# A change to a kernel

A Trainium2 kernel in raw Bass. Each change is traced through the code before it is run; then its result is given, and at the end why.

## The inputs

The reference program's inputs, by name, type and shape:

~~~text
x: float32 [3125, 256]
src: int32 [50000]
dst: int32 [50000]
edge_attr_2: float32 [50000, 2]
L0_gnn_W1: float32 [256, 128]
L0_gnn_b1: float32 [128]
L0_gnn_W2: float32 [128, 256]
L0_gnn_b2: float32 [256]
L1_gnn_W_forward: float32 [64, 256]
L1_gnn_W_reverse: float32 [64, 256]
L1_gnn_attn_forward: float32 [1, 4, 64]
L2_gnn_W0: float32 [256, 256]
L2_gnn_al0: float32 [4, 64]
L2_gnn_ar0: float32 [4, 64]
L2_gnn_W1: float32 [256, 256]
L2_gnn_al1: float32 [4, 64]
L2_gnn_ar1: float32 [4, 64]
L2_gnn_W2: float32 [256, 256]
L2_gnn_al2: float32 [4, 64]
L2_gnn_ar2: float32 [4, 64]
L3_gnn_W: float32 [256, 256]
L3_gnn_att_src: float32 [4, 64]
L3_gnn_att_dst: float32 [4, 64]
L3_gnn_bias: float32 [256]
~~~

## The kernel

This version passes the check below. Parts that the changes do not touch are left out, as marked.

~~~python
from contextlib import ExitStack
import concourse.bass as bass
from concourse import mybir
from concourse.alu_op_type import AluOpType as ALU
ACT = mybir.ActivationFunctionType
AX = mybir.AxisListType
F32 = mybir.dt.float32
F16 = mybir.dt.float16
BF16 = mybir.dt.bfloat16
I32 = mybir.dt.int32
U32 = mybir.dt.uint32
RMAX = bass.bass_isa.ReduceOp.max
P = 128
N = 3125
E = 50000
NB = -(-N // P)
NP = NB * P
T = 392
GT = 14
G = T // GT
SLOTS = 4
RING = GT // 2
TC = T // 4
PAD_ROWS = -(-P * T // NP)
TAB = (NP + PAD_ROWS) * NP
ZD = 8
ZW = TAB // P // ZD
H = 4
D = 64
# ... lines 30 to 34 left out
    def __init__(self, sem, n=0):
        self.sem, self.n = sem, n
# ... lines 37 to 45 left out
class Scope:
# ... lines 47 to 59 left out
    def sb(self, name, shape, dt):
        return self.ctx.enter_context(self.nc.sbuf_tensor(f"{self.tag}_{name}", shape, dt))
    def ps(self, name, shape, dt=F32):
        return self.ctx.enter_context(self.nc.psum_tensor(f"{self.tag}_{name}", shape, dt))
    def sem(self, name):
        self.sems.append(self.nc.alloc_semaphore(f"{self.tag}_{name}"))
        return self.sems[-1]
    def pool_dma_sem(self, name):
        return self.nc.alloc_semaphore(f"{self.tag}_{name}")
# ... lines 69 to 74 left out
LG = 16
NLG = 26
TILES = LG * NLG
# ... lines 78 to 81 left out
PLANE = [0, 0, 1, 2, 2, 2, 3, 3, 3]
class Records:
    def __init__(self, nc, ctx):
        self.dram = nc.dram_tensor("records", (P * TILES, 4), F32).ap()
        self.by_matmul = nc.dram_tensor("records_by_matmul", (P, 4 * TILES), F32).ap()
        self.rec = ctx.enter_context(nc.sbuf_tensor("rec", [P, T, 4], F32))
        self.place = ctx.enter_context(nc.sbuf_tensor("place", [P, T], U32))
        self.tile_block = ctx.enter_context(nc.sbuf_tensor("tile_block", [P, TILES], I32))
# ... lines 90 to 92 left out
def scatter_records(pool, records, n):
    for t in range(records.next, min(records.next + n, SCATTERED)):
        pool.indirect_dma_start(out=records.dram, out_offset=bass.IndirectOffsetOnAxis(records.place[:, t:t + 1], 0),
                                in_=records.rec[:, t, :], in_offset=None).then_inc(records.scattered, 16)
    records.next = min(records.next + n, SCATTERED)
NG = 5
BG = NB // NG
def normalise(nc, tag, x, h, records=None):
    with ExitStack() as ctx:
        s = Scope(nc, ctx, tag)
        stats = s.sb("stats", [P, NB, 6], F32)
        mv = s.sb("mv", [P, NB, 2], F32)
        sd = s.sb("sd", [P, NB], F32)
        rstd = s.sb("rstd", [P, NB], F32)
        shift = s.sb("shift", [P, NB], F32)
        eps = s.sb("eps", [P, 1], F32)
        eps_set, stats_ready, mv_ready = s.sem("eps_set"), s.sem("stats_ready"), s.sem("mv_ready")
        sd_ready, rstd_ready, shift_ready, h_done = (s.sem(n) for n in ("sd_ready", "rstd_ready", "shift_ready", "h_done"))
# ... lines 111 to 118 left out
        def _(dve):
            dve.memset(eps[:], 1e-5).then_inc(eps_set, 1)
            for g in range(NG + 1):
                if g < NG:
                    for b in range(g * BG, (g + 1) * BG):
                        dve.bn_stats(stats[:, b, :], x[:, b, :]).then_inc(stats_ready, 1)
                    dve.wait_ge(stats_ready, (g + 1) * BG)
                    for b in range(g * BG, (g + 1) * BG):
                        dve.bn_aggr(mv[:, b, :], stats[:, b, :]).then_inc(mv_ready, 1)
                if g >= 1:
                    at = group(g - 1)
                    dve.wait_ge(sd_ready, g)
                    dve.reciprocal(rstd[:, at], sd[:, at]).then_inc(rstd_ready, 1)
                    dve.wait_ge(rstd_ready, g)
                    dve.scalar_tensor_tensor(shift[:, at], mv[:, at, 0], -1.0, rstd[:, at], ALU.mult, ALU.mult).then_inc(shift_ready, 1)
        @block.scalar
        def _(act):
            act.wait_ge(eps_set, 1)
            for g in range(NG + 1):
                if g < NG:
                    act.wait_ge(mv_ready, (g + 1) * BG)
                    act.activation(sd[:, group(g)], mv[:, group(g), 1], ACT.Sqrt, bias=eps[:, 0:1]).then_inc(sd_ready, 1)
                if g >= 1:
                    act.wait_ge(shift_ready, g)
                    for b in range((g - 1) * BG, g * BG):
                        act.activation(h[:, b, :], x[:, b, :], ACT.Relu, bias=shift[:, b:b + 1],
                                       scale=rstd[:, b:b + 1]).then_inc(h_done, 1)
            act.wait_ge(h_done, NB)
UN = 4
def project(nc, tag, h, kk, weights, width, out, ident, stacked=None, loaded=None, shared=None,
            added=False, biased=None, records=None):
    full = width + (2 * H if shared is not None else 0)
    with ExitStack() as ctx:
# ... lines 152 to 156 left out
        turned = s.sb("turned", [P, UN, kk * P], F32)
# ... lines 158 to 162 left out
        turn_ready, turn_copied, made, taken = (s.sem(n) for n in (
# ... lines 164 to 176 left out
        def _(pool):
            if biased:
                pool.wait_ge(bias_in, 16)
                for g in range(NG):
                    rows = biased[0][:, g * BG:(g + 1) * BG, :]
                    pool.tensor_tensor(rows, rows, bias_all[:].to_broadcast([P, BG, 256]), ALU.add).then_inc(bias_added, 1)
                pool.wait_ge(bias_added, NG)
# ... lines 184 to 186 left out
        def _(pe):
            if stacked:
                pe.wait_ge(w_in, 48)
                for k in range(kk):
                    last = pe.transpose(ps_o[:, 0, k * P:(k + 1) * P], raw[:, k * P:(k + 1) * P], ident[:])
                last.then_inc(w_turned, 1)
            for n in range(NB + 2):
                if n < NB:
                    if n >= UN:
                        pe.wait_ge(turn_copied, n - UN + 1)
                    for k in range(kk):
                        last = pe.transpose(ps_t[:, n % UN, k * P:(k + 1) * P], h[:, n, k * P:(k + 1) * P], ident[:])
                    last.then_inc(turn_ready, 1)
# ... lines 200 to 204 left out
                if n >= 2:
                    b = n - 2
                    pe.wait_ge(turn_copied, b + 1)
                    if b >= UN:
                        pe.wait_ge(taken, b - UN + 1)
                    for k in range(kk):
                        last = pe.matmul(ps_o[:, b % UN, 0:full], turned[:, b % UN, k * P:(k + 1) * P], w[:, k, :],
                                         start=(k == 0), stop=(k == kk - 1))
                    last.then_inc(made, 1)
        @block.scalar
        def _(act):
            for n in range(NB):
                act.wait_ge(turn_ready, n + 1)
                if n >= UN:
                    act.wait_ge(made, n - UN + 1)
                act.copy(turned[:, n % UN, :], ps_t[:, n % UN, 0:kk * P]).then_inc(turn_copied, 1)
        @block.vector
        def _(dve):
            if stacked:
# ... lines 224 to 227 left out
                for k in range(2):
                    dve.tensor_tensor(products[:, k].rearrange("p c (h d) -> p c h d", h=H),
                                      w[:, :, k * D:(k + 1) * D].rearrange("p c (o d) -> p c o d", o=1).to_broadcast(by_head),
                                      vectors[:, 0, :].rearrange("p (o h d) -> p o h d", o=1, h=H).to_broadcast(by_head),
                                      ALU.mult).then_inc(w_multiplied, 1)
# ... lines 233 to 237 left out
            for n in range(NB):
                dve.wait_ge(made, n + 1)
                if added:
                    dve.wait_ge(bias_added, n // BG + 1)
                    dve.tensor_tensor(out[:, n, 0:full], out[:, n, 0:full], ps_o[:, n % UN, 0:full], ALU.add).then_inc(taken, 1)
                else:
                    dve.tensor_copy(out[:, n, 0:full], ps_o[:, n % UN, 0:full]).then_inc(taken, 1)
            dve.wait_ge(taken, NB)
def adjacency(nc, src, dst, attr, table, table_zero, zeros, room, room2, key_rows, ident, dinv, records, nodes, nodes_loaded):
    with ExitStack() as ctx:
# ... lines 248 to 254 left out
        after = s.sb("after", [P, P], BF16)
# ... lines 256 to 269 left out
        nothing = s.sb("nothing", [P, TILES], BF16)
# ... lines 271 to 274 left out
        ps_deg = s.ps("ps_deg", [P, 512])
        ps_c = s.ps("ps_c", [P, 2, 512])
        ps = [ps_c[:, u % 2, u // 2 * 64:u // 2 * 64 + 2 * GT] for u in range(SLOTS)]
        ps_s = s.ps("ps_s", [P, 4, 512])
        ps_t = ps_s[:, 0, :].rearrange("p (c q) -> p c q", c=4)
        ps_r = ps_s[:, 1:3, :]
        at = s.sb("at", [P, T, 2], F32)
        empty = s.sb("empty", [P, TILES], F32)
        of_block = room[:].rearrange("p b f -> p (b f)").bitcast(F16)[:, 0:NB * T].rearrange("p (b t) -> p b t", b=NB)
        upto = zeros[:, 0:NB * T]
        some = s.sb("some", [P, BG, T], F32)
        partial = s.sb("partial", [P, T], F32)
        place_f = s.sb("place_f", [P, T], F32)
        place_i, slot, tile = (room[:].rearrange("p b f -> p (b f)").bitcast(I32)[:, NB * 256 - (k + 1) * T:NB * 256 - k * T] for k in range(3))
        held = s.sb("held", [P, NB], F16)
        held_f = s.sb("held_f", [P, NB], F32)
        total_i = s.sb("total_i", [P, NB], I32)
        tiles = s.sb("tiles", [P, NB], F32)
        before = s.sb("before", [P, NB], F32)
        ends_t = s.sb("ends_t", [NB, 1], F32)
        tile_i = s.sb("tile_i", [P, TILES], I32)
# ... lines 296 to 302 stand in the diff
        number16 = s.sb("number16", [P, P], F16)
        tile16 = s.sb("tile16", [P, TILES], F16)
        room16, zeros16 = room[:].rearrange("p b f -> p (b f)").bitcast(BF16), zeros[:].bitcast(BF16)
        ONE = SORT * VALUES * P
# ... lines 307 to 309 left out
        ordered = room[:].rearrange("p b f -> p (b f)")[:, 0:4 * TILES]
        spot_ready, tile_ready, weighted_ready, sort_used, ordered_ready, ordered_out = (s.sem(n) for n in (
            "spot_ready", "tile_ready", "weighted_ready", "sort_used", "ordered_ready", "ordered_out"))
        attr_in, empty_set, empty_out, step_s, held_ready, held_summed, ends_ready, ends_turned, beyond_ready, beyond_summed, ranked = (
            s.sem(n) for n in ("attr_in", "empty_set", "empty_out", "step", "held_ready", "held_summed", "ends_ready", "ends_turned",
# ... lines 315 to 320 stand in the diff
                 "edges_in", "keys_ready", "keys_turned", "keys_copied", "keys_out", "consts_set", "pair_set", "same_ready",
                 "same_used", "own_ready", "counted", "picked", "cells_ready", "values_ready", "cells_free", "row_free",
                 "pool_pass", "act_pass", "sp_pass", "pe_pass"))
        numbers_set, places_set, away_ready, hot_p_ready, hot_b_ready, hot_used, rooted, dinv_ready = (
# ... lines 325 to 329 left out
        def _(sync):
            sync.dma_start(src_i[:], src).then_inc(edges_in, 16)
            sync.dma_start(dst_i[:], dst).then_inc(edges_in, 16)
            sync.dma_start(at[:], attr.rearrange("p (t c) -> p t c", c=2)).then_inc(attr_in, 16)
# ... lines 334 to 349 left out
        def _(pool):
            pool.memset(ident[:], 0.0).then_inc(ident_set, 1)
            pool.wait_ge(ident_set, 1)
            pool.affine_select(out=ident[:], in_=ident[:], compare_op=ALU.not_equal, fill=1.0, base=0,
# ... lines 354 to 362 left out
            pool.wait_ge(table_zero, ZD * 16)
            def group(n, u):
# ... lines 365 to 368 left out
                for k in range(GT):
                    pool.indirect_dma_start(out=table.rearrange("(w o) -> w o", o=1),
# ... lines 371 to 382 left out
            for n in range(PLAIN_TURNS * SLOTS, G):
                group(n, n % SLOTS)
                scatter_records(pool, records, 2)
                landed(n)
        @block.tensor
        def _(pe):
# ... lines 389 to 391 left out
            pe.wait_ge(ident_set, 2)
            for c in range(4):
                last = pe.transpose(ps_t[0:TC, c, :], key[:, c * TC:(c + 1) * TC], ident[:])
            last.then_inc(keys_turned, 1)
# ... lines 396 to 401 stand in the diff
                pe.matmul(ps_r[:, 1, 0:NB], every[:], held[:], start=True, stop=True).then_inc(held_summed, 1)
                pe.wait_ge(ends_ready, 1)
                pe.transpose(ps_r[0:NB, 0, 0:P], records.ends[:], ident[:]).then_inc(ends_turned, 1)
                pe.wait_ge(beyond_ready, 1)
                pe.matmul(ps_r[:, 1, 0:TILES], every[0:NB, :], beyond[:], start=True, stop=True).then_inc(beyond_summed, 1)
            equal, earlier = pair[:, 1:3], pair[:, 2:4]
            def sort_some(u, lo, hi):
                for a in range(lo, min(hi, SORT * VALUES)):
                    k, c = divmod(a, VALUES)
                    last = pe.matmul(ps_s[:, PLANE[c], 0:TILES], weighted[u % 2][:, k, c, :], tile_hot[u % 2][:, k, :], start=False, stop=True,
                                     skip_group_check=True)
                    if a == SORT * VALUES - 1:
                        last.then_inc(sort_used, 1)
# ... lines 415 to 419 left out
            def turn(i, sorting=False):
                for u in range(SLOTS):
# ... lines 422 to 426 left out
                    for half in range(2):
                        for r in range(RING):
# ... lines 429 to 431 left out
                            for k in range(j, GT):
                                last = pe.matmul(ps[u][:, 2 * k:2 * k + 2], same[:, r * GT + k, :], equal,
                                                 start=(j == 0 and k == 0), stop=False, skip_group_check=True)
                            last.then_inc(same_used, 1)
# ... lines 436 to 439 left out
                        for r in range(RING):
                            k = half * RING + r
                            last = pe.matmul(ps[u][:, 2 * k:2 * k + 2], own[:, half, r, :], earlier, start=False,
                                             stop=(half == 1), skip_group_check=True)
                    last.then_inc(counted, 1)
# ... lines 445 to 448 left out
                    for k in range(GT):
                        last = pe.matmul(ps_deg[:, 0:NB], hot_p[:, u % 2, k, :], hot_b[:, u % 2, k, :], start=False, stop=True,
                                         skip_group_check=True)
                    last.then_inc(hot_used, 1)
# ... lines 453 to 457 left out
            for plane in range(4):
                pe.matmul(ps_s[:, plane, 0:TILES], nothing[:, 0:P], nothing[:], start=True, stop=True, skip_group_check=True)
            with pe.Fori(2, CELL_TURNS) as i:
                turn(i, sorting=True)
            sort_operands(G - 8 + 1)
# ... lines 463 to 476 stand in the diff
            def weigh(v, m, t):
                act.wait_ge(spot_ready, m)
                act.sem_inc(act_pass, 1)
                act.wait_ge(sort_used, m)
                act.sem_inc(act_pass, 1)
                for k in range(SORT):
                    for c in range(VALUES):
                        last = act.activation(weighted[v][:, k, c, :], spot_hot[v][:, k, :], ACT.Copy, scale=values[:, c, bass.ds(t + k, 1)])
                last.then_inc(weighted_ready, 1)
            def turn(i, sorting=False):
                for u in range(SLOTS):
# ... lines 488 to 490 left out
                    for k in range(GT):
                        last = act.activation(away[:, u % 2, k, :], number[:], ACT.Abs, bias=minus_p[:, bass.ds(n * GT + k, 1)])
                    last.then_inc(away_ready, 1)
                    act.wait_ge(away_ready, n + 1)
                    act.sem_inc(act_pass, 1)
                    act.activation(hot_p[:, u % 2], away[:, u % 2], ACT.Relu, bias=one[:, 0:1], scale=-1.0).then_inc(hot_p_ready, 1)
                    act.wait_ge(cells_ready, i * SLOTS + u + 1)
                    act.sem_inc(act_pass, 1)
                    act.copy(value[:, u, :], ps[u][:, 0:2 * GT:2]).then_inc(values_ready, 1)
# ... lines 500 to 503 left out
            weigh(0, 1, 0)
            with act.Fori(2, CELL_TURNS) as i:
                turn(i, sorting=True)
            act.wait_ge(hot_used, 2 + G)
# ... lines 508 to 515 stand in the diff
            dve.memset(pair[:], 1.0).then_inc(pair_set, 1)
            dve.wait_ge(pair_set, 1)
            dve.memset(pair[:, 2:3], 0.0).then_inc(pair_set, 1)
            dve.wait_ge(edges_in, 32)
            dve.scalar_tensor_tensor(out=key[:], in0=src_i[:], scalar=float(NP), in1=dst_i[:], op0=ALU.mult,
# ... lines 521 to 532 left out
            dve.tensor_scalar(minus_p[:], p_i[:], -1.0, None, ALU.mult).then_inc(places_set, 1)
            dve.wait_ge(places_set, 2)
            dve.tensor_tensor(node_b[:], dst_i[:], minus_p[:], ALU.add).then_inc(places_set, 1)
            dve.wait_ge(places_set, 3)
            dve.wait_ge(numbers_set, 6)
            dve.tensor_scalar(node_b[:], node_b[:], 1.0 / P, None, ALU.mult).then_inc(places_set, 1)
# ... lines 539 to 544 stand in the diff
            dve.sem_inc(own_ready, 1)
            def cells(n, u):
                ts = bass.ds(n * GT, GT)
                dve.wait_ge(counted, 1 + n + 1)
                dve.wait_ge(cells_free, n + 1)
                dve.scalar_tensor_tensor(pick[:, u, :], onward[:, u, :], -1.0, ps[u][:, 1:2 * GT:2], ALU.add, ALU.is_gt).then_inc(picked, 1)
                dve.wait_ge(picked, n * 2 + 1)
                dve.tensor_tensor(pick[:, u, :], pick[:, u, :], spare[:, ts], ALU.mult).then_inc(picked, 1)
# ... lines 553 to 558 left out
            def sort_blocks():
                dve.wait_ge(attr_in, 16)
                step.add(dve.tensor_copy(records.rec[:, :, 0].bitcast(I32), src_i[:]))
                step.add(dve.tensor_copy(records.rec[:, :, 2:4], at[:]))
                link(dve.tensor_scalar(place_f[:], dst_i[:], float(N), -256.0, ALU.is_ge, ALU.mult))
# ... lines 564 to 569 left out
                dve.wait_ge(table_zero, ZD * 16)
                for b in range(NB):
                    step.add(dve.tensor_tensor_scan(upto[:, b * T:(b + 1) * T], ones[:, 0:1].to_broadcast([P, T]), of_block[:, b, :], 0.0,
                                                    ALU.mult, ALU.add))
                dve.wait_ge(step.sem, step.n)
            def rank():
# ... lines 576 to 579 left out
                link(dve.tensor_tensor_scan(records.ends[:], ones[:, 0:1].to_broadcast([P, NB]), tiles[:], 0.0, ALU.mult, ALU.add))
                link(dve.tensor_copy(before[:], ps_r[:, 0, 0:NB]))
                link(dve.tensor_tensor(tiles[:], records.ends[:], tiles[:], ALU.subtract))
                link(dve.scalar_tensor_tensor(before[:], tiles[:], float(P), before[:], ALU.mult, ALU.add))
# ... lines 584 to 589 left out
                for g in range(NG):
                    for k in range(BG):
                        b = g * BG + k
                        step.add(dve.scalar_tensor_tensor(some[:, k, :], counts[:, b, :], before[:, b:b + 1], of_block[:, b, :], ALU.add, ALU.mult))
                    dve.wait_ge(step.sem, step.n)
                    link(dve.tensor_reduce((place_f if g == 0 else partial)[:], some[:].rearrange("p b t -> p t b"), AX.X, ALU.add))
# ... lines 596 to 600 left out
                link(dve.scalar_tensor_tensor(records.place[:], slot, float(TILES), tile, ALU.mult, ALU.add))
                late = slice(SCATTERED, T)
# ... lines 603 to 608 left out
                for c in range(2):
                    first, second, third = (values[:, 3 + 3 * c + k, :] for k in range(3))
                    link(dve.tensor_copy(part16[:], at[:, late, c]))
                    link(dve.tensor_copy(first, part16[:]))
                    link(dve.tensor_tensor(third, at[:, late, c], first, ALU.subtract))
# ... lines 614 to 618 left out
            def hot_of(v, m, t):
                dve.wait_ge(sort_used, m)
                for k in range(SORT):
                    last = dve.tensor_scalar(spot_hot[v][:, k, :], number16[:], spot[:, bass.ds(t + k, 1)], None, ALU.is_equal)
                last.then_inc(spot_ready, 1)
                for k in range(SORT):
                    last = dve.tensor_scalar(tile_hot[v][:, k, :], tile16[:], tile_f[:, bass.ds(t + k, 1)], None, ALU.is_equal)
                last.then_inc(tile_ready, 1)
            def turn(i, sorting=False):
                for u in range(SLOTS):
                    n = i * SLOTS + u
                    dve.wait_ge(row_in[u], i * 16 + 16)
                    for half in range(2):
# ... lines 632 to 643 left out
                        dve.tensor_tensor(own[:, half], diagonal, after[:].rearrange("p (o q) -> p o q", o=1).to_broadcast([P, RING, P]),
                                          ALU.mult).then_inc(own_ready, 1)
# ... lines 646 to 659 left out
                turn(i, sorting=True)
            dve.wait_ge(sort_used, 2 + G - 8 + 1)
            dve.tensor_copy(ordered.rearrange("p (c j) -> p c j", c=4), ps_s[:, :, 0:TILES]).then_inc(ordered_ready, 1)
            dve.wait_ge(ordered_ready, 1)
# ... lines 664 to 670 stand in the diff
CBLK = CW // P
TURN = CS * CBLK
TURNS = NB // TURN
def gcn_pass(nc, tag, table, rhs, width, emit, per, scratch, records):
    assert TURNS * TURN + 1 == NB
    with ExitStack() as ctx:
        s = Scope(nc, ctx, tag)
        cols = s.sb("cols", [P, CS, NB, CW], F16)
        ps = s.ps("ps", [P, TURN, 512])
        chunk_in = [s.sem(f"chunk_in{u}") for u in range(CS)]
        chunk_free, sp_pass = s.sem("chunk_free"), s.sem("sp_pass")
        summed, bank_free, pe_pass, dve_step = s.sem("summed"), s.sem("bank_free"), s.sem("pe_pass"), s.sem("dve_step")
        tensors = scratch(s)
        block = ctx.enter_context(nc.Block())
# ... lines 685 to 691 stand in the diff
                for u in range(CS):
                    sync.wait_ge(chunk_free, i * CS + u + 1)
                    sync.sem_inc(sp_pass, 1)
                    sync.dma_start(cols[:, u], tab[:, :, bass.ds((i * CS + u) * CW, CW)]).then_inc(chunk_in[u], 16)
# ... lines 696 to 698 left out
        def _(pe):
            pe.sem_inc(chunk_free, CS)
            def one(u, j, bank):
                for b in range(NB):
                    last = pe.matmul(ps[:, bank, 0:width], cols[:, u, b, j * P:(j + 1) * P], rhs[:, b, :],
                                     start=(b == 0), stop=(b == NB - 1))
                last.then_inc(summed, 1)
# ... lines 706 to 719 left out
        def _(dve):
            dve.sem_inc(bank_free, TURN)
            step = Count(dve_step)
            with dve.Fori(0, TURNS) as i:
                step.enter(i, TURN * per)
                for bank in range(TURN):
                    dve.wait_ge(summed, i * TURN + bank + 1)
                    emit(dve, bass.ds(i * TURN + bank, 1), ps[:, bank, :], step, tensors)
# ... lines 728 to 730 left out
            emit(dve, slice(NB - 1, NB), ps[:, 0, :], step, tensors)
def split_scaled(nc, feats, width, dinv, scaled, parts, records):
    with ExitStack() as ctx:
# ... lines 734 to 737 left out
        groups = [slice(g * BG, (g + 1) * BG) for g in range(NG)]
        @block.gpsimd
        def _(pool):
            scatter_records(pool, records, 8)
        @block.vector
        def _(dve):
            for b in groups:
                dve.tensor_tensor(scaled[:, b, :], feats[:, b, :], spread(dinv[:, b], BG, width), ALU.mult).then_inc(step, 1)
# ... lines 746 to 751 left out
            dve.wait_ge(step, 3 * NG)
        @block.scalar
        def _(act):
            for g, b in enumerate(groups):
                act.wait_ge(step, g + 1)
                act.copy(parts[:, b, 0:width], scaled[:, b, :]).then_inc(hi_done, 1)
            for g, b in enumerate(groups):
                act.wait_ge(step, NG + g + 1)
                act.copy(parts[:, b, width:2 * width], rest[:, b, :]).then_inc(mid_done, 1)
def gcn_layers(nc, table, feats, width, dinv, bias, records):
    with ExitStack() as ctx:
# ... lines 763 to 769 left out
        with nc.Block() as block:
            @block.sync
            def _(sync):
                sync.dma_start(bias_all[:], bias.rearrange("(a n) -> a n", a=1).to_broadcast([P, width])).then_inc(bias_in, 16)
# ... lines 774 to 803 left out
BANKS = 6
# ... lines 805 to 820 left out
def edge_layer(nc, records, node_rows, ident, x):
    with ExitStack() as ctx:
# ... lines 823 to 854 left out
        ps = s.ps("ps", [P, BANKS, 512])
# ... lines 856 to 881 left out
        def _(pe):
            def sum_of(j):
# ... lines 884 to 890 left out
                pe.matmul(ps[:, j % BANKS, 0:MW], hot[:, g % 2, k, :], value[:, g % 2, k, :], start=True, stop=True).then_inc(summed, 1)
            def turn(g):
                pe.wait_ge(top_ready, g + 1)
                pe.transpose(ps_m[0:H, 0, 0:P], top[:], ident[:]).then_inc(turned, 1)
# ... lines 895 to 909 left out
        def _(act):
            act.wait_ge(hot_const, 3)
            def hot_of(g):
                if g >= 2:
                    act.wait_ge(summed, (g - 1) * LG)
                for k in range(LG):
                    j = g * LG + k
                    last = act.activation(away[:, g % 2, k, :], number[:], ACT.Abs, bias=away_from[:, j:j + 1])
                last.then_inc(away_ready, 1)
                act.wait_ge(away_ready, g + 1)
                act.activation(hot[:, g % 2], away[:, g % 2], ACT.Relu, bias=one[:, 0:1], scale=-1.0).then_inc(hot_ready, 1)
            def reverse_of(g):
# ... lines 922 to 925 left out
                for k in range(LG):
                    j = g * LG + k
                    last = act.activation(tmp[:, v, k, :], row[:, u, k, D:2 * D], ACT.Copy, scale=rec[:, j, 3:4])
                last.then_inc(reverse_ready, 1)
# ... lines 930 to 947 left out
        def _(dve):
# ... lines 949 to 968 left out
            dve.tensor_scalar(away_from[:], rec[:, :, 1], -1.0, None, ALU.mult).then_inc(hot_const, 1)
# ... lines 970 to 1024 left out
            def blocks_of(g):
                _, at = nc.values_load_multi_w_load_instructions(records.tile_block[0:1, g * LG:(g + 1) * LG],
# ... lines 1027 to 1039 left out
            for g in range(NLG):
                at = blocks_of(g - 1) if g >= 1 else None
# ... lines 1042 to 1056 left out
            at = blocks_of(NLG - 1)
# ... lines 1058 to 1087 left out
def attention_messages(nc, a, x, h, ident, records):
    node_rows = nc.dram_tensor("node_rows", (NP, F1), F32).ap()
    normalise(nc, "n1", x, h, records)
    with ExitStack() as ctx:
        rows = ctx.enter_context(nc.sbuf_tensor("l1_rows", [P, NB, F1], F32))
# ... lines 1093 to 1096 left out
HW = 3 * DW
# ... lines 1098 to 1101 left out
GB = max(WIDTHS)
# ... lines 1103 to 1113 left out
STEEP = 2.0 ** 60
assert FIRST[CHUNKS] == NB and sum(SIZES) == NB and (H * NU) % MASKS == 0
assert set(WIDTHS[:WIDE]) == {WIDTHS[0]} and set(WIDTHS[WIDE:]) == {WIDTHS[WIDE]}
def gat_terms(nc, tag, h, weights, att_src, att_dst, t, parts, er_rows, columns, ident, x=None, bias=None):
    full = 256 + 2 * H
    with ExitStack() as ctx:
        s = Scope(nc, ctx, tag)
        turned = s.sb("turned", [P, NB, 256], F32)
# ... lines 1122 to 1171 left out
        def _(pe):
            for m in range(len(PAIRS) + BEHIND):
                if m < len(PAIRS):
                    if m >= 3:
                        pe.wait_ge(turn_copied, m - 2)
                    for b in PAIRS[m]:
                        for k in range(2):
                            at = m % 3 * 512 + b % 2 * 256 + k * P
                            last = pe.transpose(ps_o[:, 1, at:at + P], h[:, b, k * P:(k + 1) * P], ident[:])
                    last.then_inc(turn_ready, 1)
                if m >= BEHIND:
# ... lines 1183 to 1185 left out
                    for b in PAIRS[m - BEHIND]:
                        for k in range(2):
                            last = pe.matmul(ps_e[:, b * 2 * H:(b + 1) * 2 * H], turned[:, b, k * P:(k + 1) * P], w[:, k, 256:full],
                                             start=(k == 0), stop=(k == 1))
            last.then_inc(terms_made, 1)
            for b in range(NB):
                if b >= 10 and b % 5 == 0:
                    pe.wait_ge(scaled, 2 * (b // 5 - 1))
                for k in range(2):
                    last = pe.matmul(ps_o[:, b // 5 % 2, b % 5 * 256:(b % 5 + 1) * 256], turned[:, b, k * P:(k + 1) * P], w[:, k, 0:256], start=(k == 0), stop=(k == 1))
# ... lines 1196 to 1201 left out
        def _(act):
            for m, pair in enumerate(PAIRS):
                act.wait_ge(turn_ready, m + 1)
                act.activation(turned[:, pair[0]:pair[-1] + 1, :].rearrange("p b f -> p (b f)"),
                               ps_o[:, 1, m % 3 * 512:m % 3 * 512 + 256 * len(pair)], ACT.Relu).then_inc(turn_copied, 1)
            act.wait_ge(step_s, CEN)
            act.activation(u[:], cen[:], ACT.Exp).then_inc(exps, 1)
            act.activation(u2[:], cen[:], ACT.Exp, scale=0.2).then_inc(exps, 1)
# ... lines 1210 to 1212 left out
            for n in range(11):
                if n < 10:
                    act.wait_ge(scaled, n + 1)
                    act.wait_ge(column_set, n + 1)
                    act.copy(part(n, 0), whole[:, n % 3]).then_inc(hi_done, 1)
                if n >= 1:
                    act.wait_ge(rest_done, n)
                    act.copy(part(n - 1, 1), whole[:, (n - 1) % 3]).then_inc(mid_done, 1)
# ... lines 1221 to 1224 left out
        def _(dve):
# ... lines 1226 to 1232 left out
            for v in range(2):
                dve.tensor_tensor(products[:, v], w[:, :, 0:256], vectors[:, v:v + 1, :].to_broadcast([P, 2, 256]), ALU.mult).then_inc(w_multiplied, 1)
# ... lines 1235 to 1238 left out
            if x is not None:
                dve.wait_ge(bias_in, 16)
                for g in range(NG):
                    rows = x[:, g * BG:(g + 1) * BG, :]
                    dve.tensor_tensor(rows, rows, bias_all[:].to_broadcast([P, BG, 256]), ALU.add).then_inc(bias_added, 1)
# ... lines 1244 to 1249 left out
            dve.tensor_scalar(ext[:, 4:8], ext[:, 8:12], -1.0, None, ALU.mult).then_inc(ext_ready, 1)
# ... lines 1251 to 1267 left out
            def column(n):
# ... lines 1269 to 1274 left out
                dve.tensor_tensor(whole[:, n % 3, :, :, 0:D].rearrange("p b h d -> p (b h) d"),
                                  ps_o[:, g % 2, 0:5 * 256].rearrange("p (n d) -> p n d", d=D),
                                  spread(weight[:, 5 * g:5 * g + 5, :].rearrange("p b h -> p (b h)"), 5 * H, D), ALU.mult).then_inc(scaled, 1)
# ... lines 1278 to 1296 left out
            if x is not None:
                dve.wait_ge(bias_added, NG)
# ... lines 1299 to 1315 left out
def attend(nc, tag, columns, t, parts, h, ident, residual, loops=None, last_x=None):
    with ExitStack() as ctx:
# ... lines 1318 to 1326 left out
        ps = s.ps("ps", [P, 2 * GB, 512])
# ... lines 1328 to 1343 left out
        def _(pe):
            pe.sem_inc(masks_free, MASKS)
            for n in range(ITEMS):
                k, nblk = n % H, WIDTHS[n // H]
                pe.wait_ge(evacuated, n + 1)
                for q, (b0, nb) in enumerate(UNITS):
                    slot = (n * NU + q) % MASKS
                    pe.wait_ge(masks_ready, n * NU + q + 1)
                    for b in range(b0, b0 + nb):
                        for j in range(nblk):
# ... lines 1354 to 1356 left out
                            last = pe.matmul(bank[:, HW:2 * HW], side[:, slot, b - b0, j * P:(j + 1) * P], parts[:, b, 1, k, :],
                                             start=False, stop=(b == NB - 1), skip_group_check=True)
                    last.then_inc(masks_free, 1)
        @block.scalar
        def _(act):
            def evacuate(n):
# ... lines 1363 to 1365 left out
                act.copy(taken[:, n % 2, 0:nblk, :], ps[:, GB * (n % 2):GB * (n % 2) + nblk, 0:2 * HW]).then_inc(evacuated, 1)
            act.sem_inc(evacuated, 2)
            for n in range(ITEMS):
                k, width = n % H, WIDTHS[n // H] * P
                act.wait_ge(er_in[n % 2], (n // 2 + 1) * 16)
                for q, (b0, nb) in enumerate(UNITS):
                    slot = (n * NU + q) % MASKS
                    act.wait_ge(masks_free, n * NU + q + 1)
                    for b in range(b0, b0 + nb):
                        last = act.activation(side[:, slot, b - b0, 0:width], er[:, n % 2, 0:width], ACT.Sigmoid,
                                              bias=t["elb"][:, b, k:k + 1], scale=STEEP)
                    last.then_inc(side_ready, 1)
# ... lines 1378 to 1381 left out
        def _(dve):
# ... lines 1383 to 1398 left out
            def scale(n):
                rows, at, k, nblk = places(n)
                dve.wait_ge(step.sem, step.n)
                step.add(dve.tensor_tensor(third(n, 0), third(n, 0), spread(t["vs"][:, k, rows, :].rearrange("p b s -> p (b s)"), 2 * nblk, DW), ALU.mult))
            def both(n):
                rows, at, k, nblk = places(n)
# ... lines 1405 to 1407 left out
            def invert(n):
                rows, at, k, nblk = places(n)
# ... lines 1410 to 1413 left out
            def divide(n):
                rows, at, k, nblk = places(n)
                dve.wait_ge(step.sem, step.n)
                step.add(dve.tensor_tensor(total[:, 0:nblk, 0:D], total[:, 0:nblk, 0:D], spread(rden[:, 0:nblk], nblk, D), ALU.mult))
            def add(n):
                rows, at, k, nblk = places(n)
# ... lines 1420 to 1424 left out
                else:
                    step.add(dve.scalar_tensor_tensor(last_x[:, rows, at], total[:, 0:nblk, 0:D], 0.0, last_x[:, rows, at], ALU.max, ALU.add))
            def positive(n, q):
# ... lines 1428 to 1440 left out
                dve.tensor_tensor(pos[:, slot, 0:nb, 0:width], cols[:, b0:b0 + nb, 0:width], side[:, slot, 0:nb, 0:width], ALU.mult).then_inc(pos_ready, 1)
# ... lines 1442 to 1448 left out
            if loops is not None:
                own.add(dve.tensor_copy(eye[:], ident[:]))
                dve.wait_ge(own.sem, own.n)
            for u in range(ITEMS * NU):
                n, q = divmod(u, NU)
                positive(n, q)
                if n >= 1:
                    {4: add_middle, 5: add_low, 6: scale}.get(q, lambda n: None)(n - 1)
# ... lines 1457 to 1461 left out
            for part in (add_middle, add_low, scale, both, invert, divide, add):
                part(ITEMS - 1)
            dve.wait_ge(step.sem, step.n)
def gat_layer(nc, tag, table, er_rows, h, ident, weights, att_src, att_dst, residual, x=None, bias=None, last_x=None):
    with ExitStack() as ctx:
# ... lines 1467 to 1471 left out
        columns = Columns(s, table, er_rows)
        gat_terms(nc, tag + "t", h, weights, att_src, att_dst, t, parts, er_rows, columns, ident, x, bias)
        attend(nc, tag + "a", columns, t, parts, h, ident, residual, x, last_x)
def program(nc, a, out):
    cells = nc.dram_tensor("table", (TAB,), F16).ap()
    table = cells[0:NP * NP].rearrange("(s d) -> s d", d=NP)
    key_rows = nc.dram_tensor("key_rows", (T, P), F32).ap()
    er_rows = nc.dram_tensor("er_rows", (NB * H, P), F32).ap()
    with ExitStack() as ctx:
        x = ctx.enter_context(nc.sbuf_tensor("x", [P, NB, 256], F32))
        h = ctx.enter_context(nc.sbuf_tensor("h", [P, NB, 256], F32))
        ident = ctx.enter_context(nc.sbuf_tensor("ident", [P, P], F32))
        c_rec = ctx.enter_context(ExitStack())
        records = Records(nc, c_rec)
        with ExitStack() as c0:
            dinv = c0.enter_context(nc.sbuf_tensor("dinv", [P, NB], F32))
            f1 = c0.enter_context(nc.sbuf_tensor("f1", [P, NB, 128], F32))
            with ExitStack() as c1:
                zeros = c1.enter_context(nc.sbuf_tensor("zeros", [P, ZW + ZW % 2], F16))
                w1 = c1.enter_context(nc.sbuf_tensor("w1", [P, 2, 128], F32))
                table_zero = nc.alloc_semaphore("table_zero")
# ... lines 1493 to 1500 stand in the diff
        c_rec.close()
        normalise(nc, "n2", x, h)
        for n in range(3):
            gat_layer(nc, f"g{n}", table, er_rows, h, ident, a[f"L2_gnn_W{n}"], a[f"L2_gnn_al{n}"], a[f"L2_gnn_ar{n}"], n < 2,
                      last_x=x if n == 2 else None)
        normalise(nc, "n3", x, h)
        gat_layer(nc, "g3", table, er_rows, h, ident, a["L3_gnn_W"], a["L3_gnn_att_src"], a["L3_gnn_att_dst"], False, x, a["L3_gnn_bias"])
# ... lines 1508 to 1519 left out
def kernel(**inputs):
# ... lines 1521 to 1528 left out
    arrays["edge_attr_2"] = np.concatenate([arrays["edge_attr_2"], np.zeros((P * T - E, 2), arrays["edge_attr_2"].dtype)]).reshape(P, 2 * T)
# ... lines 1530 to 1534 left out
~~~

## The check

Each version is built for the chip and then run in the instruction-level simulator with its race detector on. The run must end, and the outputs must be finite and agree with the reference within bounds. A version can fail by a data race, a semaphore race, a deadlock, NaN or inf, wrong values, a read of memory that it has not written, or a refusal by the build. The simulator fills memory that was never written with NaN and refuses most reads of bytes that still belong to an earlier tile. The race detector takes semaphore waits and drains, with what follows from them, as order. Queue order serves between TensorE's matmuls and transposes, except in the row-tile case below; on another engine it does not order a compute instruction's write after an earlier compute instruction's read, whatever the distance. It also counts as data races, when nothing orders them, two engines on one PSUM bank and 32-partition quadrant, reads included; two matmuls from different row tiles of one tiling mode into one bank and quadrant; and two Pool instructions in which different Q7 cores both read or both write the same 16 partitions, the cores being counted from each operand's start partition. A wait on an engine's compute instruction covers its earlier compute instructions. Most reads of SBUF or PSUM bytes last written under another tensor's name are refused, padding included.

## Change 1, to the kernel above

~~~diff
--- before.py
+++ after.py
@@ -296,7 +296,7 @@
         beyond = s.sb("beyond", [NB, TILES], BF16)
         every = s.sb("every", [P, P], BF16)
         ones = s.sb("ones", [P, 1], F16)
-        numbers = room2[:].rearrange("p b f -> p (b f)")
+        numbers = some[:].rearrange("p b t -> p (b t)")
         values = numbers[:, 0:VALUES * SORTED].rearrange("p (c t) -> p c t", c=VALUES)
         spot, tile_f = (numbers[:, (VALUES + k) * SORTED:(VALUES + k + 1) * SORTED] for k in range(2))
         part16 = s.sb("part16", [P, SORTED], BF16)
@@ -315,6 +315,15 @@
                                "beyond_ready", "beyond_summed", "ranked"))
         zeros_set, x_padded, ident_set = s.sem("zeros_set"), s.sem("x_padded"), s.sem("ident_set")
         x, x_in, w1, w1_in = nodes
+        stats = s.sb("stats", [P, NB, 6], F32)
+        mv = s.sb("mv", [P, NB, 2], F32)
+        sd, rstd, shift = (s.sb(n, [P, NB], F32) for n in ("sd", "rstd", "shift"))
+        eps = s.sb("eps", [P, 1], F32)
+        turned = some[:].rearrange("p b t -> p (b t)")[:, 0:UN * 256].rearrange("p (u f) -> p u f", u=UN)
+        node_t = [ps_s[:, 1 + u, 0:256] for u in range(2)]
+        node_o = [ps_s[:, 3, u * P:(u + 1) * P] for u in range(UN)]
+        eps_set, stats_ready, mv_ready, sd_ready, rstd_ready, shift_ready, h_done, turn_ready, turn_copied, made, made_taken = (s.sem(n) for n in (
+            "eps_set", "stats_ready", "mv_ready", "sd_ready", "rstd_ready", "shift_ready", "h_done", "turn_ready", "turn_copied", "made", "made_taken"))
         (edges_in, keys_ready, keys_turned, keys_copied, keys_out, consts_set, pair_set, same_ready, same_used, own_ready,
          counted, picked, cells_ready, values_ready, cells_free, row_free, pool_pass, act_pass, sp_pass, pe_pass) = (
              s.sem(n) for n in (
@@ -396,6 +405,24 @@
             pe.sem_inc(hot_used, 2)
             pe.wait_ge(numbers_set, 6)
             pe.matmul(ps_deg[:, 0:NB], nothing[:, 0:P], nothing[:, 0:NB], start=True, stop=False, skip_group_check=True)
+            pe.wait_ge(nodes_loaded, 48)
+            for n in range(NB + 2):
+                if n < NB:
+                    pe.wait_ge(h_done, n + 1)
+                    if n >= 2:
+                        pe.wait_ge(turn_copied, n - 1)
+                    for k in range(2):
+                        last = pe.transpose(node_t[n % 2][:, k * P:(k + 1) * P], room[:, n, k * P:(k + 1) * P], ident[:])
+                    last.then_inc(turn_ready, 1)
+                if n >= 2:
+                    b = n - 2
+                    pe.wait_ge(turn_copied, b + 1)
+                    if b >= UN:
+                        pe.wait_ge(made_taken, b - UN + 1)
+                    for k in range(2):
+                        last = pe.matmul(node_o[b % UN], turned[:, b % UN, k * P:(k + 1) * P], w1[:, k, :], start=(k == 0), stop=(k == 1),
+                                         skip_group_check=True)
+                    last.then_inc(made, 1)
             def rank_sums():
                 pe.wait_ge(held_ready, 1)
                 pe.matmul(ps_r[:, 0, 0:NB], after[:], held[:], start=True, stop=True)
@@ -463,14 +490,31 @@
             sort_some(0, 0, SORT * VALUES)
         @block.scalar
         def _(act):
-            act.wait_ge(zeros_set, 1)
-            for q in range(ZD):
-                act.dma_start(table.rearrange("(q p w) -> q p w", q=ZD, p=P)[q], zeros[:, 0:ZW]).then_inc(table_zero, 16)
             full = (NB - 1) * P
             act.dma_start(x[:, 0:NB - 1, :], rows_of(x_in[0:full, :])).then_inc(nodes_loaded, 16)
             act.wait_ge(x_padded, 1)
             act.dma_start(x[0:N - full, NB - 1, :], x_in[full:N, :]).then_inc(nodes_loaded, 16)
             act.dma_start(w1[:], w1_in.rearrange("(k p) n -> p k n", p=P)).then_inc(nodes_loaded, 16)
+            act.wait_ge(zeros_set, 1)
+            for q in range(ZD):
+                act.dma_start(table.rearrange("(q p w) -> q p w", q=ZD, p=P)[q], zeros[:, 0:ZW]).then_inc(table_zero, 16)
+            act.wait_ge(eps_set, 1)
+            for g in range(NG):
+                act.wait_ge(mv_ready, (g + 1) * BG)
+                act.activation(sd[:, g * BG:(g + 1) * BG], mv[:, g * BG:(g + 1) * BG, 1], ACT.Sqrt, bias=eps[:, 0:1]).then_inc(sd_ready, 1)
+            def turn_out(b):
+                act.wait_ge(turn_ready, b + 1)
+                if b >= UN:
+                    act.wait_ge(made, b - UN + 1)
+                act.copy(turned[:, b % UN, :], node_t[b % 2]).then_inc(turn_copied, 1)
+            for b in range(NB):
+                if b % BG == 0:
+                    act.wait_ge(shift_ready, b // BG + 1)
+                act.activation(room[:, b, :], x[:, b, :], ACT.Relu, bias=shift[:, b:b + 1], scale=rstd[:, b:b + 1]).then_inc(h_done, 1)
+                if b >= 2:
+                    turn_out(b - 2)
+            for b in range(NB - 2, NB):
+                turn_out(b)
             act.sem_inc(values_ready, SLOTS)
             act.wait_ge(numbers_set, 6)
             act.wait_ge(places_set, 3)
@@ -508,8 +552,9 @@
             act.activation(root[:], ps_deg[:, 0:NB], ACT.Sqrt, bias=one[:, 0:1]).then_inc(rooted, 1)
         @block.vector
         def _(dve):
+            dve.memset(x[:, NB - 1, :], 0.0).then_inc(x_padded, 1)
             dve.memset(zeros[:].bitcast(U32), 0).then_inc(zeros_set, 1)
-            dve.memset(x[:, NB - 1, :], 0.0).then_inc(x_padded, 1)
+            dve.memset(eps[:], 1e-5).then_inc(eps_set, 1)
             dve.memset(empty[:], 0.0).then_inc(empty_set, 1)
             dve.wait_ge(empty_set, 1)
             dve.memset(empty[:].rearrange("p (j c) -> p j c", c=4)[:, :, 1], -1.0).then_inc(empty_set, 1)
@@ -539,6 +584,26 @@
             dve.wait_ge(places_set, 4)
             dve.wait_ge(keys_turned, 1)
             dve.tensor_copy(key_t[:], ps_t[0:TC, :, :]).then_inc(keys_copied, 1)
+            def first_nodes():
+                dve.wait_ge(nodes_loaded, 48)
+                for g in range(NG + 1):
+                    if g < NG:
+                        for b in range(g * BG, (g + 1) * BG):
+                            dve.bn_stats(stats[:, b, :], x[:, b, :]).then_inc(stats_ready, 1)
+                        dve.wait_ge(stats_ready, (g + 1) * BG)
+                        for b in range(g * BG, (g + 1) * BG):
+                            dve.bn_aggr(mv[:, b, :], stats[:, b, :]).then_inc(mv_ready, 1)
+                    if g >= 1:
+                        at = slice((g - 1) * BG, g * BG)
+                        dve.wait_ge(sd_ready, g)
+                        dve.reciprocal(rstd[:, at], sd[:, at]).then_inc(rstd_ready, 1)
+                        dve.wait_ge(rstd_ready, g)
+                        dve.scalar_tensor_tensor(shift[:, at], mv[:, at, 0], -1.0, rstd[:, at], ALU.mult, ALU.mult).then_inc(shift_ready, 1)
+                for b in range(NB):
+                    dve.wait_ge(made, b + 1)
+                    dve.tensor_copy(room2[:, b, :], node_o[b % UN]).then_inc(made_taken, 1)
+                dve.wait_ge(made_taken, NB)
+            first_nodes()
             dve.wait_ge(keys_ready, 2)
             dve.wait_ge(pair_set, 2)
             dve.sem_inc(row_free, SLOTS)
@@ -664,7 +729,6 @@
             dve.wait_ge(rooted, 1)
             dve.reciprocal(dinv[:], root[:]).then_inc(dinv_ready, 1)
             dve.wait_ge(dinv_ready, 1)
-            dve.wait_ge(nodes_loaded, 48)
 PLAIN_TURNS = 2
 CW = 256
 CS = 4
@@ -685,7 +749,7 @@
         tab = table.rearrange("(b p) d -> p b d", p=P)
         @block.gpsimd
         def _(pool):
-            scatter_records(pool, records, 88)
+            scatter_records(pool, records, 98)
         @block.sync
         def _(sync):
             with sync.Fori(0, TURNS) as i:
@@ -1493,8 +1557,6 @@
                 nodes_loaded = nc.alloc_semaphore("nodes_loaded")
                 adjacency(nc, a["src"], a["dst"], a["edge_attr_2"], cells, table_zero, zeros, h, f1, key_rows, ident, dinv, records,
                           (x, a["x"], w1, a["L0_gnn_W1"]), nodes_loaded)
-                normalise(nc, "n0", x, h, records)
-                project(nc, "p0", h, 2, None, 128, f1, ident, None, w1, records=records)
             gcn_layers(nc, table, f1, 128, dinv, a["L0_gnn_b1"], records)
             project(nc, "p1", f1, 1, a["L0_gnn_W2"], 256, x, ident, added=True, biased=(x, a["L0_gnn_b2"]), records=records)
         attention_messages(nc, a, x, h, ident, records)
~~~

### Trace

1. The diff, hunk by hunk.
 - `numbers` becomes a view of `some` ([P, BG, T], F32) instead of `room2`; `values`, `spot` and `tile_f` follow it.
 - New SBUF: `stats`, `mv`, `sd`, `rstd`, `shift`, `eps`. `turned` is a view of `some`. New PSUM views: `node_t` in planes 1 and 2 of `ps_s`, `node_o` in plane 3. Eleven new semaphores.
 - PE: transposes and matmuls for NB = 25 blocks, through `node_t` and `node_o`.
 - ACT: the node loads move ahead of the table zeroing; Sqrt, Relu into `room`, and copies into `turned` are added.
 - DVE: the `x` memset goes first, an `eps` memset is added, and `first_nodes()` runs after the key copy. The late `wait_ge(nodes_loaded, 48)` is removed.
 - `gcn_pass` scatters 98 instead of 88. The calls to `normalise` "n0" and `project` "p0" are removed.

2. Sizes of the views. `some` holds 5 * 392 = 1960 words per partition. `turned` needs UN * 256 = 1024, which fits. `numbers` needs 11 * SORTED words (VALUES is 9 by the length of `PLANE`, plus 2). SORTED is defined in omitted lines, so an exact bound cannot be formed; 1960 / 11 allows 178. The new tensors add 600 + 200 + 3 * 100 + 4 = 1104 bytes plus padding, which is small, and the total cannot be formed.

3. Start of ACT and the loads. ACT issues the first `x` DMA and then waits `x_padded` 1, which DVE's first instruction now supplies. The second DMA writes the last block's partitions 0 to 52 after that memset, while the first writes blocks 0 to 23, so they are disjoint. ACT then waits `zeros_set` and issues the eight table DMAs. DVE issues those memsets without waiting on ACT, so there is no cycle. Three DMAs share `nodes_loaded`, but every reader waits for the full 48, so no intermediate count is taken for one transfer. This closes.

4. Statistics handshake. DVE g = 0: five `bn_stats`, wait `stats_ready` 5, five `bn_aggr` to `mv_ready` 5. ACT g = 0 waits `eps_set` 1 and `mv_ready` 5, giving `sd_ready` 1. DVE g = 1 produces `mv_ready` 10, waits `sd_ready` 1, then `rstd_ready` 1, then `shift_ready` 1. At g = 5 only the second half runs, ending at `shift_ready` 5. ACT finishes all five Sqrts before its block loop, and DVE's last group needs only `sd_ready` 5. No cycle. ACT reads `x` after `mv_ready`, which follows DVE's wait on 48, so the loads are ordered for ACT as well.

5. Transpose ring. Transpose n writes `node_t[n % 2]`, plane 1 + n % 2. n = 0 waits `h_done` 1; n = 2 waits `turn_copied` 1; n = 24 waits `turn_copied` 23. Does PE write a plane while ACT reads it? ACT's copy of block n - 2 is the last reader of that plane, and `pe.wait_ge(turn_copied, n - 1)` covers exactly that copy. The other plane is a separate 2 KiB bank (512 fp32). ACT's copy b waits `turn_ready` b + 1. Closed for planes 1 and 2.

6. Progress of that ring. ACT runs Relu 0, 1, 2 and then `turn_out(0)`. PE needs `h_done` 3 and `turn_copied` 1 for transpose 2, and ACT supplies both. `turn_out(4)` needs `made` 1; PE makes matmul 0 at n = 2 after `turn_copied` 1. At the tail, ACT's `turn_out(23)` and `turn_out(24)` need `made` 20 and 21, issued at n = 21 and 22. PE n = 24 needs `turn_copied` 23, supplied by `turn_out(22)` in ACT's b = 24 trip. No deadlock.

7. Reuse of `turned` slots. ACT's copy b waits `made` b - 3, which is set by matmul b - 4, the last reader of slot b % 4. PE's matmul b waits `turn_copied` b + 1. This closes.

8. Output ring, where only the column changes. `node_o = [ps_s[:, 3, u * P:(u + 1) * P] for u in range(UN)]`: `ps_s` is [P, 4, 512] fp32, so plane 3 is one bank and the four slots are columns 0:128, 128:256, 256:384 and 384:512 of it. PE's guard is `if b >= UN: pe.wait_ge(made_taken, b - UN + 1)`, a guard by column slot. DVE's reader is `dve.wait_ge(made, b + 1)` followed by `dve.tensor_copy(room2[:, b, :], node_o[b % UN])`.
 Question: is anything ordering DVE's read of block 0 against PE's write of block 1?
 First trips: matmul 0 gives `made` 1, and DVE copy 0 may start, reading plane 3 on all four quadrants. PE at n = 3 takes b = 1: it waits `h_done` 4, `turn_copied` 2 and then `turn_copied` 2 again. There is no `made_taken` wait, because b < 4. Those semaphores come from ACT, whose Relu and copy depend on `shift_ready`, `turn_ready` and, from block 4, `made`. None depends on `made_taken`. Hence matmul 1 writes plane 3 with no order against copy 0 reading plane 3.
 Middle trip b = 10: PE waits `made_taken` 7, covering copies 0 to 6. Copies 7, 8 and 9 may still read the bank while matmul 10 writes it.
 Last trip b = 24: it waits `made_taken` 21, leaving copies 21, 22 and 23 unordered.
 The Trainium skill's PSUM page says a TensorE write beside a VectorE read in one bank and quadrant collides even at disjoint columns, and that guards belong to bank × quadrant. The earlier `project` used `ps_o[:, b % UN, 0:full]`, one bank per slot, where the same count sufficed. Followed to a failure.

9. Accumulation bits in the same bank. `start=(k == 0)` of block b + 1 clears the bits of the whole bank, but k = 0 and k = 1 of one block are adjacent on PE with no other matmul into plane 3 between them, so each pair accumulates correctly. Values are not spoiled by this.

10. Reuse afterwards. DVE ends with `dve.wait_ge(made_taken, NB)`, which follows `made` 25. All PE reads of `turned` and `room` are then complete, and ACT's writes precede them through `turn_copied` and `h_done`. Later DVE writes to `room` and `some` are ordered. In `rank`, `some` is reduced by linked steps before the printed `values` writes. `room2` gets the features after `made`, and `values` no longer overwrites it. `ps_t` is plane 0, apart from the new planes.

11. Scatter count. The records previously scattered in the removed calls are taken up by 98; the amounts in the removed calls and the definition of SCATTERED are in omitted lines, so nothing is concluded here.

12. Weighing. The one fault found is on plane 3 of `ps_s`: PE writes one column slot while DVE may read another, from blocks 0 and 1 onward, and no chain of waits joins the two. It needs no rare schedule, since the ordering is missing for every neighbouring pair. The handshakes around it close without deadlock. The space and view sizes remain partly unseen but show no sign of refusal. The forecast is a data race reported as a PSUM bank conflict.

Verdict before the run: it fails with a data race (chance of passing: 4 in 100).

### Result

The version failed with a data race.

~~~text
PsumBankConflict: PSUM bank conflict (core 0): DVE READ(adj_ps_s) and the earlier PE WRITE(adj_ps_s) both use PSUM bank 6, partitions 0-31, and nothing orders them: the earlier instruction is PE instruction #21 and engine DVE is only synchronized with PE instructions through #13.
Prior Instruction I-1481 :  PE Matmult out=[dt.float32@adj_ps_s_set+1792:[[2048, 128], [1, 128]]] in=[dt.float32@w1_set+128:[[256, 128], [1, 128]], dt.float32@adj_some_set+640:[[1960, 128], [1, 128]]] start_tensor_calc=False stop_tensor_calc=True tile_size=(128, 128) tile_position=(0, 0)  update:S[adj_made]++1
Current Instruction I-6591 : DVE TensorCopy wait:S[adj_made]>=1 out=[dt.float32@f1_set:[[3200, 128], [1, 128]]] in=[dt.float32@adj_ps_s_set+1536:[[2048, 128], [1, 128]]]  update:S[adj_made_taken]++1
~~~

## Trying a fix

Step 8 found it: all four `node_o` slots share plane 3, bank 6. DVE's copy at +1536 is block 0's, synchronized through PE #13; PE #21 at +1792 is block 2's matmul. PE must wait for copy b - 1; counting `made_taken` supplies that without another bank.

~~~diff
--- before.py
+++ after.py
@@ -418,6 +418,6 @@
                     b = n - 2
                     pe.wait_ge(turn_copied, b + 1)
-                    if b >= UN:
-                        pe.wait_ge(made_taken, b - UN + 1)
+                    if b >= 1:
+                        pe.wait_ge(made_taken, b)
                     for k in range(2):
                         last = pe.matmul(node_o[b % UN], turned[:, b % UN, k * P:(k + 1) * P], w1[:, k, :], start=(k == 0), stop=(k == 1),
~~~

Matmul b now follows copy b - 1, and each copy already follows its own matmul, so PE and DVE alternate on plane 3. The wait closes no cycle: DVE reaches its copies after all five groups, for which ACT has finished its Sqrts before its block loop, and copy b - 1 needs only `made` b. No space changes. What remains is a fault hidden behind this one, in omitted uses of `room2` or in the scatter counts; neither shows a sign of failing. Chance of passing: 85 in 100.

The patched version passed the check.

The run confirms that the new wait removes the conflict and that no deadlock or second fault follows; the patched version was not run on a chip. The patch cures the fault: with one bank, each copy must be ordered against every matmul of another block, and the patch puts copy b - 1 before matmul b. Waiting in PE is one way to give that order. It gives up the overlap of a matmul with the previous block's copy. Alternating plane 3 with plane 0, whose `ps_t` DVE has read by then, could keep that overlap, but no run tested it.

## Why change 1 failed

The deciding rule is in the Trainium skill's PSUM page: TensorE writes and VectorE reads are kept apart by bank and quadrant, not by column. Before the change, `ps_o[:, b % UN, 0:full]` gave each slot likely a bank of its own (its allocation is left out), so a count by slot was also a count by bank. By that page a chip is harmed too where the two accesses overlap in time, with error 1004 and mostly wrong data in colliding reads; not run there.

The trace in hindsight. Step 8 decided it: it named the bank, the guard that counts slots, and the DVE copy. It worked the pair of copy 0 and matmul 1, while the message names copy 0 and block 2's matmul; both lack order for the same reason. Step 11 says the removed calls' records "are taken up by 98", which rests on left-out amounts; the printed change is only 88 to 98. Step 2 left space open; the failing version was built and ran, which settles it, and the patched version allocates nothing more. The pass also covers the handshakes of steps 3 to 7 and the reuse in step 10, as far as the simulator checks.

To carry over. When a ring of PSUM slots is packed from a bank each into columns of one bank, recheck the waits: each TensorE write must be ordered, before or after, against another engine's read of any slot in that bank that shares a 32-partition quadrant with it, not only of its own columns.
